# A change to a kernel

A Trainium2 kernel in raw Bass. Each change is traced through the code before it is run; then its result is given, and at the end why.

## The reference

~~~python
import numpy as np
import jax
import jax.numpy as jnp
def _softmax(x, axis=-1):
    return jax.nn.softmax(x, axis=axis)
def _gelu(x):
    return jax.nn.gelu(x, approximate=True)
def _silu(x):
    return jax.nn.silu(x)
def _sigmoid(x):
    return jax.nn.sigmoid(x)
def _layernorm(x, axis=-1, eps=1e-05):
    m = jnp.mean(x, axis=axis, keepdims=True)
    v = jnp.var(x, axis=axis, keepdims=True)
    return (x - m) / jnp.sqrt(v + eps)
def _scatter_add(tgt, idx, src, axis=0):
    return tgt.at[idx].add(src)
def _segment_sum(src, seg, n):
    return jax.ops.segment_sum(src, seg, n)
kernel_name = 'mk_seq_postln_d1_jaxref_r4_b8af93'
def setup_inputs(seed: int=0):
    np.random.seed(seed)
    _w = jnp.asarray
    def _L0_attn_setup():
        import jax, jax.numpy as jnp
        import numpy as np
        OFFSETS = sorted(set(range(0, 33)) | {48, 64, 96, 128, 192, 64, 96, 128, 192, 256, 384})
        B, N, D, H = (2, 512, 256, 16)
        HD = D // H
        def _shift(t, delta, n):
            if delta == 0:
                return t
            if delta >= n:
                return jnp.zeros_like(t)
            return jnp.pad(t[:, :, :n - delta], ((0, 0), (0, 0), (delta, 0), (0, 0)))
        key = jax.random.key(seed)
        ks = jax.random.split(key, 4)
        x = jax.random.normal(ks[0], (B, N, D), jnp.float32)
        Wqkv = jax.random.normal(ks[1], (D, 3 * D), jnp.float32) * D ** (-0.5)
        bqkv = jnp.zeros((3 * D,), jnp.float32)
        Wout = jax.random.normal(ks[2], (D, D), jnp.float32) * D ** (-0.5)
        bout = jnp.zeros((D,), jnp.float32)
        Wgate = jax.random.normal(ks[3], (D, D), jnp.float32) * D ** (-0.5)
        bgate = jnp.full((D,), 2.0, jnp.float32)
        alphas = np.linspace(0.2, 2.0, H, dtype=np.float32)
        deltas = np.log1p(np.asarray(OFFSETS, dtype=np.float32))
        pos_bias = jnp.asarray(-deltas[:, None] * alphas[None, :], jnp.float32)
        return dict(x=x, Wqkv=Wqkv, bqkv=bqkv, Wout=Wout, bout=bout, Wgate=Wgate, bgate=bgate, pos_bias=pos_bias)
    _L0_attn_in = _L0_attn_setup()
    def _L0_ffn_setup():
        import jax, jax.numpy as jnp
        import numpy as np
        B, T, C, E, K, CAP, H = (8, 512, 256, 8, 2, 1024, 1024)
        key = jax.random.key(seed)
        ks = jax.random.split(key, 6)
        s = 0.02
        return {'x': jax.random.normal(ks[0], (B, T, C), jnp.float32), 'rw1': s * jax.random.normal(ks[1], (C, H), jnp.float32), 'rb1': jnp.zeros((H,), jnp.float32), 'rw2': s * jax.random.normal(ks[2], (H, E), jnp.float32), 'rb2': jnp.zeros((E,), jnp.float32), 'ew1': s * jax.random.normal(ks[3], (E, C, H), jnp.float32), 'eb1': jnp.zeros((E, H), jnp.float32), 'ew2': s * jax.random.normal(ks[4], (E, H, C), jnp.float32), 'eb2': jnp.zeros((E, C), jnp.float32)}
    _L0_ffn_in = _L0_ffn_setup()
    _d = {'L0_attn_x': _L0_attn_in['x'], 'L0_attn_Wqkv': _L0_attn_in['Wqkv'], 'L0_attn_bqkv': _L0_attn_in['bqkv'], 'L0_attn_Wout': _L0_attn_in['Wout'], 'L0_attn_bout': _L0_attn_in['bout'], 'L0_attn_Wgate': _L0_attn_in['Wgate'], 'L0_attn_bgate': _L0_attn_in['bgate'], 'L0_attn_pos_bias': _L0_attn_in['pos_bias'], 'L0_ffn_rw1': _L0_ffn_in['rw1'], 'L0_ffn_rb1': _L0_ffn_in['rb1'], 'L0_ffn_rw2': _L0_ffn_in['rw2'], 'L0_ffn_rb2': _L0_ffn_in['rb2'], 'L0_ffn_ew1': _L0_ffn_in['ew1'], 'L0_ffn_eb1': _L0_ffn_in['eb1'], 'L0_ffn_ew2': _L0_ffn_in['ew2'], 'L0_ffn_eb2': _L0_ffn_in['eb2']}
    _x0 = _d['L0_attn_x']
    _d['L0_attn_x'] = jax.random.normal(jax.random.fold_in(jax.random.key(seed), 1), (16, 512, 256), dtype=_x0.dtype)
    del _x0
    return _d
def reference(L0_attn_x, L0_attn_Wqkv, L0_attn_bqkv, L0_attn_Wout, L0_attn_bout, L0_attn_Wgate, L0_attn_bgate, L0_attn_pos_bias, L0_ffn_rw1, L0_ffn_rb1, L0_ffn_rw2, L0_ffn_rb2, L0_ffn_ew1, L0_ffn_eb1, L0_ffn_ew2, L0_ffn_eb2):
    def _L0_attn_ref(x, Wqkv, bqkv, Wout, bout, Wgate, bgate, pos_bias):
        import jax, jax.numpy as jnp
        import numpy as np
        OFFSETS = sorted(set(range(0, 33)) | {48, 64, 96, 128, 192, 64, 96, 128, 192, 256, 384})
        B, N, D, H = (2, 512, 256, 16)
        HD = D // H
        def _shift(t, delta, n):
            if delta == 0:
                return t
            if delta >= n:
                return jnp.zeros_like(t)
            return jnp.pad(t[:, :, :n - delta], ((0, 0), (0, 0), (delta, 0), (0, 0)))
        b, n, d = x.shape
        scale = HD ** (-0.5)
        qkv = x @ Wqkv + bqkv
        q, k, v = jnp.split(qkv, 3, axis=-1)
        q = q.reshape(b, n, H, HD).transpose(0, 2, 1, 3)
        k = k.reshape(b, n, H, HD).transpose(0, 2, 1, 3)
        v = v.reshape(b, n, H, HD).transpose(0, 2, 1, 3)
        scores = jnp.stack([jnp.einsum('bhnd,bhnd->bhn', q, _shift(k, delta, n)) for delta in OFFSETS], axis=-1) * scale
        scores = scores + pos_bias.T[None, :, None, :]
        invalid = jnp.arange(n)[:, None] < jnp.asarray(OFFSETS)[None, :]
        scores = jnp.where(invalid[None, None], -jnp.inf, scores)
        alpha = jax.nn.softmax(scores, axis=-1)
        out = jnp.zeros_like(q)
        for i, delta in enumerate(OFFSETS):
            out = out + alpha[..., i:i + 1] * _shift(v, delta, n)
        flat = out.transpose(0, 2, 1, 3).reshape(b, n, d)
        gate = jax.nn.sigmoid(x @ Wgate + bgate)
        return flat * gate @ Wout + bout
    def _L0_ffn_ref(x, rw1, rb1, rw2, rb2, ew1, eb1, ew2, eb2):
        import jax, jax.numpy as jnp
        import numpy as np
        B, T, C, E, K, CAP, H = (8, 512, 256, 8, 2, 1024, 1024)
        Bx, Tx, Cx = x.shape
        N = Bx * Tx
        logits = jax.nn.relu(x @ rw1 + rb1) @ rw2 + rb2
        vals, ids = jax.lax.top_k(logits, K)
        probs = jax.nn.softmax(vals, axis=-1)
        ids_f = ids.reshape(N * K)
        probs_f = probs.reshape(N * K)
        xr = jnp.repeat(x.reshape(N, Cx), K, axis=0)
        m = jax.nn.one_hot(ids_f, E, dtype=jnp.int32)
        pos = jnp.cumsum(m, axis=0) - 1
        pos_tok = jnp.take_along_axis(pos, ids_f[:, None], axis=1)[:, 0]
        keep = (pos_tok < CAP).astype(x.dtype)
        pos_c = jnp.clip(pos_tok, 0, CAP - 1)
        disp = jnp.zeros((E, CAP, Cx), x.dtype).at[ids_f, pos_c].add(xr * keep[:, None])
        h = jax.nn.relu(jnp.einsum('enc,ech->enh', disp, ew1) + eb1[:, None, :])
        eo = jnp.einsum('enh,ehc->enc', h, ew2) + eb2[:, None, :]
        y = eo[ids_f, pos_c] * (probs_f * keep)[:, None]
        return y.reshape(Bx, Tx, K, Cx).sum(axis=2)
    x = L0_attn_x
    x = _layernorm(x + _L0_attn_ref(x, L0_attn_Wqkv, L0_attn_bqkv, L0_attn_Wout, L0_attn_bout, L0_attn_Wgate, L0_attn_bgate, L0_attn_pos_bias), axis=-1)
    x = _layernorm(x + _L0_ffn_ref(x, L0_ffn_rw1, L0_ffn_rb1, L0_ffn_rw2, L0_ffn_rb2, L0_ffn_ew1, L0_ffn_eb1, L0_ffn_ew2, L0_ffn_eb2), axis=-1)
    return x
_drawn_inputs = setup_inputs
def setup_inputs(seed=0):
    import zlib
    import numpy as np
    out = dict(_drawn_inputs(seed))
    spreads = {'L0_attn_bqkv': (0.0, 0.1),
     'L0_attn_bout': (0.0, 0.1),
     'L0_attn_bgate': (2.0, 0.6),
     'L0_ffn_rb1': (0.0, 0.1),
     'L0_ffn_rb2': (0.0, 0.1),
     'L0_ffn_eb1': (0.0, 0.422),
     'L0_ffn_eb2': (0.0, 0.1)}
    factors = {}
    for name, (base, spread) in spreads.items():
        noise = np.random.default_rng([zlib.crc32(name.encode()), seed]).standard_normal(out[name].shape)
        drawn = base * np.exp(spread * noise) if base else spread * noise
        out[name] = jnp.asarray(drawn.astype(out[name].dtype))
    for name, factor in factors.items():
        out[name] = (out[name] * factor).astype(out[name].dtype)
    return out
~~~

## The kernel

This version passes the check below. Parts that the changes do not touch are left out, as marked.

~~~python
import concourse.bass as bass
from concourse import mybir
from contextlib import ExitStack
FP32 = mybir.dt.float32
F16 = mybir.dt.float16
U32 = mybir.dt.uint32
I32 = mybir.dt.int32
ALU = mybir.AluOpType
ACT = mybir.ActivationFunctionType
AX = mybir.AxisListType
P = 128
B, N, D, H = 16, 512, 256, 16
HD = D // H
TILES = N // P
# ... lines 15 to 18 left out
FAR_STEP = 16
E, CAP, FF = 8, 1024, 1024
# ... lines 21 to 26 stand in the diff
NEG16 = -30000.0
DROPPED = 65536.0
PAIRS = H // 2
STACK = 64
MROW = 3 * HD
KST = MROW + 1
# ... lines 33 to 36 left out
CLEARINGS = 8
# ... lines 38 to 57 left out
POOL_HEADS = (0, 2, 3, 5, 9, 11, 13, 14)
# ... lines 59 to 61 left out
class Apart:
    def __init__(self, eng, passed):
        self.eng, self.passed = eng, passed
    def wait_ge(self, sem, value):
        self.eng.wait_ge(sem, value)
        if not isinstance(value, int):
            self.eng.sem_inc(self.passed, 1)
class Batch:
    def __init__(self, i, c, width=2):
        self.i, self.c, self.width = i, c, width
    def at(self, k, plus=0):
        v = k * self.c + plus
        return v if self.i is None else self.i * (self.width * k) + v
    def half(self, k, plus=0):
        v = k * (self.c // self.width) + plus
        return v if self.i is None else self.i * k + v
    @property
    def par(self):
        return self.c % self.width
    def shift(self, d):
        return Batch(self.i, self.c + d, self.width)
    def in_range(self):
        return self.i is not None or 0 <= self.c < B
def wait(eng, sem, value):
    if not isinstance(value, int) or value > 0:
        eng.wait_ge(sem, value)
# ... lines 88 to 108 left out
    bank, before = GP[FIRST_LOOP, stage, part, k]
    it = n.shift(-AHEAD[stage])
    return bank, it.at(GP_PER, before - FIRST_LOOP * GP_PER)
def run_iterations(eng, name, head, part, tail=None):
# ... lines 113 to 129 left out
    with eng.Fori(FIRST_LOOP // 2, (LAST_LOOP + 1) // 2) as i:
        one(Batch(i, 0))
        one(Batch(i, 1))
    for c in range(LAST_LOOP + 1, B + 2):
        one(Batch(None, c))
# ... lines 135 to 140 stand in the diff
    out_rows = out.rearrange("b n d -> (b n) d")
    def dram(name, shape, dt):
        return nc.dram_tensor(name, shape, dt, kind="Internal").ap()
    bias_vec = dram("bias_vec", (H, P, P + N), FP32)
    near_vec = dram("near_vec", (H, 32, 96), F16)
# ... lines 146 to 161 stand in the diff
def attention(nc, g):
    ctx = ExitStack()
    with ctx:
        def sb(name, shape, dt):
            return ctx.enter_context(nc.sbuf_tensor(name, shape, dt))
        def pb(name, shape, dt):
# ... lines 168 to 174 stand in the diff
        pos_bias = g["pos_bias"]
        score_bias = sb("score_bias", [P, 2, PAIRS, N], FP32)
# ... lines 177 to 186 left out
        wr2 = sb("wr2", [P, HT, 2 * E], F16)
        bqk = sb("bqk", [P, 4], FP32)
        bvg = sb("bvg", [P, 2 * D], FP32)
# ... lines 190 to 198 stand in the diff
        rows32 = sb("rows32", [P, 4, N], FP32)
        qk16 = sb("qk16", [P, 2, 4, N], F16)
        qs = [sb(f"qs{i}", [P, PAIRS, N], F16) for i in range(2)]
        ks = [sb(f"ks{i}", [P, PAIRS, N], F16) for i in range(2)]
# ... lines 203 to 216 left out
        stats = sb("stats", [P, TILES, 6], FP32)
        mv = sb("mv", [P, TILES, 2], FP32)
        veps = sb("veps", [P, TILES], FP32)
# ... lines 220 to 226 stand in the diff
        top = sb("top", [P, TILES, 8], FP32)
        topi = sb("topi", [P, TILES, 8], U32)
        topf = sb("topf", [P, TILES, 2], FP32)
        onehot = sb("onehot", [P, TILES, 2, E], FP32)
        chosen = sb("chosen", [P, TILES, E], F16)
        rpos = sb("rpos", [P, TILES, E], FP32)
        rover = sb("rover", [P, TILES, E], FP32)
# ... lines 234 to 240 stand in the diff
        gp = [pb(f"gp{i}", [P, 512], FP32) for i in range(GP_BANKS)]
        st = [pb(f"st{i}", [P, 512], FP32) for i in range(ST_BANKS)]
        opv = pb("opv", [P, 2, TILES, VW], FP32)
        setup(nc, g, locals())
        sp_passed, dve_passed, pool_passed = sem("sp_passed"), sem("dve_passed"), sem("pool_passed")
# ... lines 246 to 262 left out
        rstd_ready, y_ready = sem("rstd_ready"), sem("y_ready")
        yh_ready, yl_ready, y_stored = sem("yh_ready"), sem("yl_ready"), sem("y_stored")
        hid_lo = sem("hid_lo")
# ... lines 266 to 272 stand in the diff
            return gp[bank]
        def drained(eng, n, stage, part, k):
            bank, before = gp_slot(n, stage, part, k)
            eng.wait_ge(gp_drained[bank], before + 1)
# ... lines 277 to 286 left out
        def split_done(eng, n, h):
            mine = [g for g in range(H) if (g in POOL_HEADS) == (h in POOL_HEADS)]
# ... lines 289 to 296 left out
        block = ctx.enter_context(nc.Block())
        @block.sync
        def _(sync):
            sp = Apart(sync, sp_passed)
            def load_x(n):
                wait(sp, xh_ready, n.at(1))
                wait(sp, xl_ready, n.at(1))
                sync.dma_start(xin[:, :, :], g["x_rows"][bass.ds(n.at(N), N), :].rearrange("(t p) d -> p t d", p=P)).then_inc(x_loaded, 16)
            def head(n, h):
                if not n.in_range():
                    return
# ... lines 308 to 314 stand in the diff
                    if n.i is not None or n.c > 0:
                        drained(sp, n.shift(-1), "outp", "w", 1)
                    sync.dma_start(xres[:, :, :], g["x_rows"][bass.ds(n.at(N), N), :].rearrange("(t p) d -> p t d", p=P)).then_inc(xres_loaded, 16)
            def proj(n, part):
# ... lines 319 to 321 left out
                sp.wait_ge(qk_split, n.at(4, 2 * w + 2))
# ... lines 323 to 355 left out
            def load_tables():
                for e in range(2):
                    for half in range(2):
                        r = STACK * e + 32 * half
                        sync.dma_start(near_mask[r:r + 32, :, :], window(near_vec, e, 31, 32, 64)).then_inc(tables_in, 16)
                    for gg in range(2):
                        sync.dma_start(far_mask[STACK * e:STACK * e + 32, gg, :, :], window(far_vec, e, 31, 32, 32)).then_inc(tables_in, 16)
# ... lines 363 to 372 stand in the diff
                bank, before = gp_slot(n, stage, part, k)
                wait(pe, gp_drained[bank], before)
# ... lines 375 to 387 left out
            def scores(n, h):
                p, e = h // 2, h % 2
                rows = slice(STACK * e, STACK * e + KST)
# ... lines 391 to 438 left out
            def maxp(n, part):
# ... lines 440 to 453 left out
                for e in (range(2) if part[:4] == "near" else (int(part[3]) % 2,)):
# ... lines 455 to 457 left out
                    if part[:4] == "near":
                        i = int(part[4])
                        rows = slice(r0, r0 + (2 if i == 0 else 1) * 32)
# ... lines 461 to 542 left out
            def weights(n, h):
                bank, before = st_slot(n, h, 2)
                act.wait_ge(st_drained[bank], before + 1)
                wait(act, pv_done, n.at(H, h - 1))
                nc.scalar.activation(p16[:, h % 2, 0, :], sc[:, h % 2, :], ACT.Exp)
                nc.scalar.activation(sc[:, h % 2, :], sc[:, h % 2, :], ACT.Exp).then_inc(exp_ready, 1)
            def tail(it, k):
                if head_at(it, k):
                    weights(*head_at(it, k))
                if k % 2 == 1 and head_at(it, k - 2):
                    evacuate_values(*head_at(it, k - 2))
# ... lines 554 to 623 left out
        def _(dve):
# ... lines 625 to 717 left out
            def rank(n, part):
                RS = 12
                def step(k, instruction):
                    instruction.then_inc(r_step, 1)
                    (alone if k == 2 else dve).wait_ge(r_step, n.at(RS, k))
# ... lines 723 to 739 left out
                elif part == "c":
# ... lines 741 to 747 left out
                    dve.wait_ge(r_step, n.at(RS, 6))
                    nc.vector.tensor_scalar(rover[:, :, :], rpos[:, :, :], float(CAP), DROPPED, ALU.is_ge, ALU.mult).then_inc(r_step, 1)
                    gp_done(nc.vector.tensor_tensor(taken[:, :], bank[:, E * TILES:E * (TILES + 1)], taken[:, :], ALU.add), n, "rank", "c", 0)
                    dve.wait_ge(w_step, n.at(2, 2))
                    nc.vector.tensor_tensor(rprob[:, :, 1], rexp[:, :], rprob[:, :, 0], ALU.mult).then_inc(rprob_ready, 1)
                    dve.wait_ge(r_step, n.at(RS, 7))
                    step(8, nc.vector.tensor_tensor(rpos[:, :, :], rpos[:, :, :], rover[:, :, :], ALU.add))
                    step(9, nc.vector.tensor_tensor(rpos[:, :, :], rpos[:, :, :], expert_row[:, :, :], ALU.add))
# ... lines 756 to 769 stand in the diff
                last = nc.vector.memset(near_mask[STACK * e + 32:STACK * e + 64, :, 0:32], NEG16)
            last.then_inc(mask_ready, 1)
            run_iterations(dve, "dve", head, dict(proj=proj, maxp=maxp, gate0=gate, gate=gate, outp=outp, rout=rout, rank=rank))
        @block.gpsimd
        def _(gpsimd):
# ... lines 775 to 800 left out
            def rank(n, part):
                if part[0] == "s":
                    if part == "s0":
                        if n.i is None and n.c == 0:
                            pool.wait_ge(cleared, 16 * CLEARINGS)
                        pool.wait_ge(sidx_ready, n.at(1, 1))
                        pool.wait_ge(yh_ready, n.at(1, 1))
                        pool.wait_ge(yl_ready, n.at(1, 1))
                    t = int(part[1])
                    for k in range(2):
                        nc.gpsimd.indirect_dma_start(
                            out=disp[:, :], out_offset=bass.IndirectOffsetOnAxis(ap=sidx[:, t, k:k + 1], axis=0),
                            in_=y16[:, t, :], in_offset=None, bounds_check=SLOTS - 1, oob_is_err=False).then_inc(scattered, 16)
            def gate(n, part):
                if part == "mul":
                    pool.wait_ge(og_hi, n.at(1, 1))
                    nc.gpsimd.tensor_tensor(og16[:, 1, :, :].rearrange("q t d -> q (t d)"), og[:, :, :].rearrange("q a d -> q (a d)"),
                                            og16[:, 0, :, :].rearrange("q t d -> q (t d)"), ALU.subtract).then_inc(og_lo, 1)
# ... lines 819 to 823 left out
            pool.wait_ge(scattered, 128 * B)
def setup(nc, g, a):
    with ExitStack() as ctx:
        def sem(name):
            return ctx.enter_context(nc.semaphore(name))
        ident, zero_rows = g["ident"], a["y16"]
        bias_vec, near_vec, far_vec, disp, pos_bias = g["bias_vec"], g["near_vec"], g["far_vec"], g["disp"], g["pos_bias"]
# ... lines 831 to 847 left out
        loaded, stored = sem("setup_loaded"), sem("setup_stored")
        hi, lo = sem("setup_hi"), sem("setup_lo")
        base, vec_base, vec_done, biased = sem("setup_base"), sem("vec_base"), sem("vec_done"), sem("setup_biased")
# ... lines 851 to 858 left out
        with nc.Block() as block:
            @block.sync
            def _(sp):
                for dst, src in loads:
                    sp.dma_start(dst, src, allow_slow_non_contiguous=True).then_inc(loaded, 16)
                sp.wait_ge(vec_done, 1)
                for vec, copies, src in ((bias_vec, P, vec_b), (near_vec, 32, vec_n), (far_vec, 32, vec_f)):
                    sp.dma_start(vec, src.unsqueeze(1).to_broadcast([H, copies, vec.shape[2]])).then_inc(stored, 16)
                sp.wait_ge(stored, 48)
            @block.gpsimd
            def _(pool):
# ... lines 870 to 879 left out
                nc.gpsimd.affine_select(out=ident[:, :], in_=ident[:, :], compare_op=ALU.not_equal, fill=1.0,
                                        base=0, pattern=[[-1, P]], channel_multiplier=1)
                nc.gpsimd.affine_select(out=a["before_mat"][:, :], in_=a["before_mat"][:, :], compare_op=ALU.is_gt, fill=0.0,
                                        base=0, pattern=[[1, P]], channel_multiplier=-1).then_inc(base, 1)
                count += 1
                pool.wait_ge(base, count)
                for e in range(2):
                    r = STACK * e
                    for t, rows, c0, blocks in ((a["sel_rest"], slice(r, r + 32), 0, 4), (a["sel_first"], slice(r, r + 32), 32, 3),
                                                (a["sel_first"], slice(r + 32, r + 64), 0, 1)):
                        v = t[rows, c0:c0 + 32 * blocks].rearrange("r (b q) -> r b q", q=32)
                        nc.gpsimd.affine_select(out=v, in_=v, compare_op=ALU.not_equal, fill=1.0, base=0,
                                                pattern=[[0, blocks], [-1, 32]], channel_multiplier=1).then_inc(base, 1)
# ... lines 893 to 901 stand in the diff
                act.wait_ge(loaded, 16 * len(loads))
                for src, h, _ in splits:
                    nc.scalar.activation(h, src, ACT.Copy, scale=WS).then_inc(hi, 1)
                nc.scalar.mul(a["bqk"][:, 0:2], a["bqk"][:, 0:2], HD ** -0.5)
            @block.vector
            def _(dve):
# ... lines 908 to 928 left out
def experts(nc, g):
    ROWS = 512
    GROUPS = CAP // ROWS
    RT = ROWS // P
    with ExitStack() as ctx:
        def sb(name, shape, dt):
# ... lines 935 to 951 stand in the diff
        act_passed = sem("experts_act_passed")
        b1_in, b2_in, w1_in, w2_in = sem("b1_in"), sem("b2_in"), sem("w1_in"), sem("w2_in")
        w1_hi, w1_lo, w2_hi, w2_lo = sem("w1_hi"), sem("w1_lo"), sem("w2_hi"), sem("w2_lo")
        rows_in = [sem(f"rows_in{i}") for i in range(2)]
        tr_full = [sem(f"tr_full{i}") for i in range(2)]
        tr_drained = [sem(f"tr_drained{i}") for i in range(2)]
# ... lines 958 to 964 stand in the diff
                step(Batch(None, c), 1)
            with eng.Fori(1, E // 2 - 1) as i:
                for c in range(2):
                    step(Batch(i, c), 0)
                    step(Batch(i, c), 1)
            for c in range(E - 2, E):
                step(Batch(None, c), 0)
                step(Batch(None, c), 1)
        def nxt(e, gr):
            return (e, 1) if gr == 0 else (e.shift(1), 0)
        def prev(e, gr):
            return (e, 0) if gr == 1 else (e.shift(-1), 1)
        def exists(e):
            return e.i is not None or 0 <= e.c < E
        with nc.Block() as block:
            @block.sync
            def _(sp):
                def load_w1(e):
                    wait(sp, w1_lo, e.at(1))
                    sp.dma_start(w1s[:, :, :], g["ew1"].rearrange("e (c p) n -> p (e c) n", p=P)[:, bass.ds(e.at(CT), CT), :]).then_inc(w1_in, 16)
                def load_w2(e):
                    wait(sp, w2_lo, e.at(1))
# ... lines 987 to 996 stand in the diff
                load_w2(Batch(None, 0))
                load_rows(Batch(None, 0), 1)
                sp.dma_start(b2[:, :, :].rearrange("p e d -> p (e d)"), g["eb2"].rearrange("e d -> (e d)").partition_broadcast(P)).then_inc(b2_in, 16)
                def step(e, gr):
# ... lines 1001 to 1012 stand in the diff
                    pe.wait_ge(rows_in[gr], e.at(16, 16))
                    for i in range(2):
                        wait(pe, tr_drained[i], e.at(2, gr))
# ... lines 1016 to 1049 left out
                def step(e, gr):
                    up_product(e, gr)
                    if exists(nxt(e, gr)[0]):
                        transposes(*nxt(e, gr))
                    if exists(prev(e, gr)[0]):
                        down_product(*prev(e, gr))
# ... lines 1056 to 1062 left out
            def _(act):
                alone = Apart(act, act_passed)
# ... lines 1065 to 1076 left out
                def step(e, gr):
                    wait(alone, dn_full, e.at(4, 2 * gr - 2))
                    for h in range(HT):
                        alone.wait_ge(up_full, e.at(16, 8 * gr + h + 1))
                        wait(alone, h_lo, e.at(16, 8 * gr + h - 1))
                        nc.scalar.activation(h16[:, gr, 0, h, :], up[h % 4][:, :], ACT.Relu, bias=g_b1(e, h), scale=1.0 / WS)
                        nc.scalar.activation(h32[:, h % 2, :], up[h % 4][:, :], ACT.Relu, bias=g_b1(e, h), scale=1.0 / WS).then_inc(up_drained, 1)
                    if exists(nxt(e, gr)[0]):
                        row_evacuation(act, nc.scalar.copy, 1, *nxt(e, gr))
                    if exists(e.shift(1)):
                        (split_w1 if gr == 0 else split_w2)(e.shift(1))
# ... lines 1088 to 1091 left out
            def _(dve):
                def split_w1(e):
                    dve.wait_ge(w1_hi, e.at(1, 1))
                    nc.vector.scalar_tensor_tensor(w1[e.par][:, 1, :, :], w1s[:, :, :], WS, w1[e.par][:, 0, :, :], ALU.mult, ALU.subtract).then_inc(w1_lo, 1)
# ... lines 1096 to 1112 stand in the diff
                    if exists(nxt(e, gr)[0]):
                        row_evacuation(dve, nc.vector.tensor_copy, 0, *nxt(e, gr))
                    if exists(e.shift(1)):
                        (split_w1 if gr == 0 else split_w2)(e.shift(1))
                    if exists(prev(e, gr)[0]):
                        down_evacuation(*prev(e, gr))
                run(dve, step)
                down_evacuation(Batch(None, E - 1), 1)
def combine(nc, g):
    BUFS = 4
    with ExitStack() as ctx:
        def sb(name, shape, dt):
# ... lines 1125 to 1226 stand in the diff
def kernel(**inputs):
    import numpy as _np
# ... lines 1229 to 1241 left out
~~~

## The check

Each version is built for the chip and then run in the instruction-level simulator with its race detector on. The run must end, and the outputs must be finite and agree with the reference within bounds. A version can fail by a data race, a semaphore race, a deadlock, NaN or inf, wrong values, a read of memory that it has not written, or a refusal by the build. The simulator fills memory that was never written with NaN and refuses most reads of bytes that still belong to an earlier tile.

## Change 1, to the kernel above

~~~diff
--- before.py
+++ after.py
@@ -21,6 +21,9 @@
 HT = FF // P
 TOK = B * N
 SLOTS = E * CAP
+TAIL = 8
+ROW = 2 * D + TAIL
+SPARE = N
 LN_EPS = 1e-5
 WS = 64.0
 NEG = -1e30
@@ -135,6 +138,8 @@
 def head_at(it, k):
     n = it.shift(k // H)
     return (n, k % H) if n.in_range() else None
+def tail(rows, dt):
+    return rows[:, :, 2 * D:ROW].bitcast(dt)
 def build(nc, x, Wqkv, bqkv, Wout, bout, Wgate, bgate, pos_bias,
           rw1, rb1, rw2, rb2, ew1, eb1, ew2, eb2, out):
     x_rows = x.rearrange("b n d -> (b n) d")
@@ -146,16 +151,14 @@
     far_vec = dram("far_vec", (H, 32, 64), F16)
     qk_dram = [dram(f"qk_dram{i}", (4, D, N), F16) for i in range(2)]
     m_dram = [dram(f"m_dram{i}", (H, N), F16) for i in range(2)]
-    xln = dram("xln", (TOK, D), FP32)
-    disp = dram("disp", (SLOTS, 2 * D), F16)
-    eo = dram("eo", (SLOTS, D), FP32)
+    xln = dram("xln", (TOK + SPARE, D), FP32)
+    disp = dram("disp", (SLOTS, ROW), F16)
     outer = ExitStack()
     with outer:
         def keep(name, shape, dt):
             return outer.enter_context(nc.sbuf_tensor(name, shape, dt))
         ident = keep("ident", [P, P], F16)
-        gslot = keep("gslot", [P, TOK // P * 2], U32)
-        gweight = keep("gweight", [P, TOK // P * 2], FP32)
+        expert_id = keep("expert_id", [P, E], FP32)
         attention(nc, locals())
         experts(nc, locals())
         combine(nc, locals())
@@ -168,7 +171,7 @@
             return ctx.enter_context(nc.psum_tensor(name, shape, dt))
         def sem(name):
             return ctx.enter_context(nc.semaphore(name))
-        ident, gslot, gweight = g["ident"], g["gslot"], g["gweight"]
+        ident, expert_id = g["ident"], g["expert_id"]
         xln, disp, qk_dram = g["xln"], g["disp"], g["qk_dram"]
         m_dram = g["m_dram"]
         bias_vec, near_vec, far_vec = g["bias_vec"], g["near_vec"], g["far_vec"]
@@ -190,9 +193,9 @@
         bo = sb("bo", [P, D], FP32)
         br1 = sb("br1", [P, HT], FP32)
         br2 = sb("br2", [P, TILES, E], FP32)
-        expert_id = sb("expert_id", [P, E], FP32)
         expert_row = sb("expert_row", [P, TILES, E], FP32)
         taken = sb("taken", [P, E], FP32)
+        token_id = sb("token_id", [P, TILES], FP32)
         xin = sb("xin", [P, TILES, D], FP32)
         x16 = sb("x16", [P, 2, TILES, D], F16)
         featT = sb("featT", [P, 2, CT, N], F16)
@@ -220,7 +223,7 @@
         halfneg = sb("halfneg", [P, TILES], FP32)
         rstd = sb("rstd", [P, TILES], FP32)
         nmr = sb("nmr", [P, TILES], FP32)
-        y16 = sb("y16", [P, TILES, 2 * D], F16)
+        y16 = sb("y16", [P, TILES, ROW], F16)
         hid16 = sb("hid16", [P, 2, HT, N], F16)
         oden = sb("oden", [P, TILES * H, HD], FP32)
         lg = sb("lg", [P, TILES, E], FP32)
@@ -234,7 +237,6 @@
         rprod = sb("rprod", [P, TILES, 2, E], FP32)
         rslot = sb("rslot", [P, TILES, 2], FP32)
         sidx = sb("sidx", [P, TILES, 2], U32)
-        rkeep = sb("rkeep", [P, TILES, 2], FP32)
         rdiff = sb("rdiff", [P, TILES], FP32)
         rexp = sb("rexp", [P, TILES], FP32)
         rprob = sb("rprob", [P, TILES, 2], FP32)
@@ -266,7 +268,7 @@
         r_step, w_step, chosen_ready = sem("r_step"), sem("w_step"), sem("chosen_ready")
         diff_ready, rexp_ready, sidx_ready = sem("diff_ready"), sem("rexp_ready"), sem("sidx_ready")
         scattered, cleared = sem("scattered"), sem("cleared")
-        tables_in, mask_ready = sem("tables_in"), sem("mask_ready")
+        tables_in, mask_ready, spare_in = sem("tables_in"), sem("mask_ready"), sem("spare_in")
         def full(eng, n, stage, part, k):
             bank, before = gp_slot(n, stage, part, k)
             eng.wait_ge(gp_full[bank], before + 1)
@@ -308,7 +310,7 @@
                 if n.i is None and n.c == 0 and 1 <= h <= CLEARINGS:
                     rows = slice((h - 1) * SLOTS // CLEARINGS, h * SLOTS // CLEARINGS)
                     sync.dma_start(disp[rows, :].rearrange("(b p t) d -> p b (t d)", p=P, t=TILES),
-                                   y16[:, :, :].rearrange("p t d -> p (t d)").unsqueeze(1).to_broadcast([P, SLOTS // CLEARINGS // P // TILES, 2 * TILES * D])).then_inc(cleared, 16)
+                                   y16[:, :, :].rearrange("p t d -> p (t d)").unsqueeze(1).to_broadcast([P, SLOTS // CLEARINGS // P // TILES, TILES * ROW])).then_inc(cleared, 16)
                 if h == 0 and n.shift(2).in_range() and not (n.i is None and n.c + 2 >= B):
                     load_x(n.shift(2))
                 if h == 9:
@@ -363,10 +365,12 @@
                 for e in range(2):
                     sync.dma_start(score_bias[:, e, :, :], window(bias_vec, e, P - 1, P, N)).then_inc(tables_in, 16)
             load_x(Batch(None, 0))
+            sync.dma_start(xln[TOK:TOK + SPARE, :], g["x_rows"][0:SPARE, :]).then_inc(spare_in, 16)
             load_tables()
             load_x(Batch(None, 1))
             run_iterations(sync, "sp", head, dict(proj=proj, maxp=maxp, outp=outp))
             sp.wait_ge(y_stored, 16 * B)
+            sp.wait_ge(spare_in, 16)
         @block.tensor
         def _(pe):
             def unit(n, stage, part, k):
@@ -756,14 +760,12 @@
                     step(10, nc.vector.tensor_tensor(rprod[:, :, :, :], onehot[:, :, :, :], rpos[:, :, :].unsqueeze(2).to_broadcast([P, TILES, 2, E]), ALU.mult))
                     step(11, nc.vector.tensor_reduce(rslot[:, :, :], rprod[:, :, :, :], AX.X, ALU.add))
                     wait(dve, scattered, n.at(128))
-                    nc.vector.tensor_copy(sidx[:, :, :], rslot[:, :, :]).then_inc(sidx_ready, 1)
-                    nc.vector.tensor_scalar(gslot[:, bass.ds(n.at(2 * TILES), 2 * TILES)], rslot[:, :, :].rearrange("q t k -> q (t k)"),
-                                            float(SLOTS - 1), None, ALU.min)
-                    nc.vector.tensor_scalar(rkeep[:, :, :], rslot[:, :, :], float(SLOTS), None, ALU.is_lt).then_inc(r_step, 1)
-                    dve.wait_ge(r_step, n.at(RS, 12))
+                    nc.vector.tensor_copy(sidx[:, :, :], rslot[:, :, :])
+                    nc.vector.tensor_copy(tail(y16, U32)[:, :, 0], token_id[:, :])
                     dve.wait_ge(rprob_ready, n.at(1, 1))
-                    nc.vector.tensor_tensor(gweight[:, bass.ds(n.at(2 * TILES), 2 * TILES)], rprob[:, :, :].rearrange("q t k -> q (t k)"),
-                                            rkeep[:, :, :].rearrange("q t k -> q (t k)"), ALU.mult)
+                    nc.vector.tensor_copy(tail(y16, FP32)[:, :, 1:3], rprob[:, :, :])
+                    nc.vector.tensor_copy(tail(y16, FP32)[:, :, 3], topf[:, :, 0]).then_inc(sidx_ready, 1)
+                    nc.vector.tensor_scalar(token_id[:, :], token_id[:, :], float(N), None, ALU.add).then_inc(r_step, 1)
             rprob_ready = sem("rprob_ready")
             dve.wait_ge(tables_in, 160)
             for e in range(2):
@@ -893,9 +895,11 @@
                         count += 1
                         pool.wait_ge(base, count)
                 for e in range(E):
-                    nc.gpsimd.memset(a["expert_id"][:, e:e + 1], float(e))
+                    nc.gpsimd.memset(g["expert_id"][:, e:e + 1], float(e))
                     nc.gpsimd.memset(a["expert_row"][:, :, e:e + 1], float(e * CAP))
                 nc.gpsimd.memset(a["taken"][:, :], 0.0)
+                nc.gpsimd.iota(a["token_id"][:, :], pattern=[[P, TILES]], base=0, channel_multiplier=1, allow_small_or_imprecise_dtypes=True)
+                nc.gpsimd.iota(tail(zero_rows, U32)[:, :, 0], pattern=[[1, TILES]], base=TOK, channel_multiplier=TILES)
                 nc.gpsimd.memset(a["halfneg"][:, :], -0.5)
             @block.scalar
             def _(act):
@@ -935,17 +939,21 @@
             return ctx.enter_context(nc.sbuf_tensor(name, shape, dt))
         def sem(name):
             return ctx.enter_context(nc.semaphore(name))
-        ident, disp, eo = g["ident"], g["disp"], g["eo"]
+        ident, disp, xln, expert_id = g["ident"], g["disp"], g["xln"], g["expert_id"]
         w1s, w2s = sb("w1s", [P, CT, FF], FP32), sb("w2s", [P, HT, D], FP32)
         w1 = [sb(f"w1_{i}", [P, 2, CT, FF], F16) for i in range(2)]
         w2 = [sb(f"w2_{i}", [P, 2, HT, D], F16) for i in range(2)]
         b1 = sb("b1", [P, E, HT], FP32)
         b2 = sb("b2", [P, E, D], FP32)
-        rows = sb("rows", [P, 2, RT, 2 * D], F16)
+        rows = sb("rows", [P, 2, RT, ROW], F16)
         rowsT = sb("rowsT", [P, 2, 2, CT, ROWS], F16)
         h32 = sb("h32", [P, 2, ROWS], FP32)
         h16 = sb("h16", [P, 2, 2, HT, ROWS], F16)
         y = sb("y", [P, 2, RT, D], FP32)
+        place = sb("place", [P, 2, RT], U32)
+        first = sb("first", [P, 2, RT], FP32)
+        second = sb("second", [P, 2, RT], FP32)
+        weight = sb("weight", [P, 2, RT], FP32)
         tr = [ctx.enter_context(nc.psum_tensor(f"tr{i}", [P, 512], FP32)) for i in range(2)]
         up = [ctx.enter_context(nc.psum_tensor(f"up{i}", [P, 512], FP32)) for i in range(4)]
         dn = [ctx.enter_context(nc.psum_tensor(f"dn{i}", [P, 512], FP32)) for i in range(2)]
@@ -958,7 +966,9 @@
         up_full, up_drained = sem("up_full"), sem("up_drained")
         h_lo = sem("h_lo")
         dn_full, dn_drained = sem("dn_full"), sem("dn_drained")
-        y_out = [sem(f"y_out{i}") for i in range(2)]
+        place_ready, w_part, w_ready = sem("place_ready"), sem("w_part"), sem("w_ready")
+        y_ready = sem("expert_y_ready")
+        y_added = [sem(f"y_added{i}") for i in range(2)]
         def run(eng, step):
             for c in range(2):
                 step(Batch(None, c), 0)
@@ -987,10 +997,9 @@
                     sp.dma_start(w2s[:, :, :], g["ew2"].rearrange("e (c p) n -> p (e c) n", p=P)[:, bass.ds(e.at(HT), HT), :]).then_inc(w2_in, 16)
                 def load_rows(e, gr):
                     wait(sp, tr_full[1], e.at(2, gr - 1))
+                    wait(sp, w_ready, e.at(2, gr - 1))
+                    wait(sp, place_ready, e.at(2, gr - 1))
                     sp.dma_start(rows[:, gr, :, :], disp[bass.ds(e.at(CAP, gr * ROWS), ROWS), :].rearrange("(t p) d -> p t d", p=P)).then_inc(rows_in[gr], 16)
-                def store(e, gr):
-                    sp.wait_ge(dn_drained, e.at(4, 2 * gr + 2))
-                    sp.dma_start(eo[bass.ds(e.at(CAP, gr * ROWS), ROWS), :].rearrange("(t p) d -> p t d", p=P), y[:, gr, :, :]).then_inc(y_out[gr], 16)
                 load_rows(Batch(None, 0), 0)
                 load_w1(Batch(None, 0))
                 sp.dma_start(b1[:, :, :], g["eb1"].rearrange("e (h p) -> p e h", p=P), allow_slow_non_contiguous=True).then_inc(b1_in, 16)
@@ -1001,12 +1010,31 @@
                     if exists(e.shift(1)):
                         (load_w1 if gr == 0 else load_w2)(e.shift(1))
                         load_rows(e.shift(1), gr)
+                run(sp, step)
+            @block.gpsimd
+            def _(pool):
+                def places(e, gr):
+                    pool.wait_ge(rows_in[gr], e.at(16, 16))
+                    wait(pool, y_added[gr], e.at(16 * RT))
+                    nc.gpsimd.tensor_copy(place[:, gr, :], tail(rows[:, gr, :, :], U32)[:, :, 0]).then_inc(place_ready, 1)
+                def add(e, gr):
+                    if gr == 0:
+                        for i in range(2):
+                            wait(pool, y_added[i], e.at(16 * RT))
+                    pool.wait_ge(y_ready, e.at(2, gr + 1))
+                    pool.wait_ge(place_ready, e.at(2, gr + 1))
+                    for t in range(RT):
+                        nc.gpsimd.indirect_dma_start(out=xln[:, :], out_offset=bass.IndirectOffsetOnAxis(ap=place[:, gr, t:t + 1], axis=0),
+                                                     in_=y[:, gr, t, :], in_offset=None, bounds_check=TOK + SPARE - 1, oob_is_err=True,
+                                                     compute_op=ALU.add).then_inc(y_added[gr], 16)
+                def step(e, gr):
+                    places(e, gr)
                     if exists(prev(e, gr)[0]):
-                        store(*prev(e, gr))
-                run(sp, step)
-                store(Batch(None, E - 1), 1)
+                        add(*prev(e, gr))
+                run(pool, step)
+                add(Batch(None, E - 1), 1)
                 for i in range(2):
-                    sp.wait_ge(y_out[i], 16 * E)
+                    pool.wait_ge(y_added[i], 16 * RT * E)
             @block.tensor
             def _(pe):
                 def transposes(e, gr):
@@ -1096,17 +1124,34 @@
                 def split_w2(e):
                     dve.wait_ge(w2_hi, e.at(1, 1))
                     nc.vector.scalar_tensor_tensor(w2[e.par][:, 1, :, :], w2s[:, :, :], WS, w2[e.par][:, 0, :, :], ALU.mult, ALU.subtract).then_inc(w2_lo, 1)
+                def weights(e, gr):
+                    dve.wait_ge(rows_in[gr], e.at(16, 16))
+                    mine = expert_id[:, bass.ds(e.at(1), 1)].to_broadcast([P, RT])
+                    kept = tail(rows[:, gr, :, :], FP32)
+                    nc.vector.tensor_tensor(first[:, gr, :], kept[:, :, 3], mine, ALU.is_equal)
+                    nc.vector.tensor_tensor(second[:, gr, :], kept[:, :, 3], mine, ALU.not_equal).then_inc(w_part, 1)
+                    dve.wait_ge(w_part, e.at(4, 2 * gr + 1))
+                    nc.vector.tensor_tensor(first[:, gr, :], first[:, gr, :], kept[:, :, 1], ALU.mult)
+                    nc.vector.tensor_tensor(second[:, gr, :], second[:, gr, :], kept[:, :, 2], ALU.mult).then_inc(w_part, 1)
+                    dve.wait_ge(w_part, e.at(4, 2 * gr + 2))
+                    nc.vector.tensor_tensor(weight[:, gr, :], first[:, gr, :], second[:, gr, :], ALU.add).then_inc(w_ready, 1)
                 def down_evacuation(e, gr):
                     for u in range(2):
                         dve.wait_ge(dn_full, e.at(4, 2 * gr + u + 1))
-                        wait(dve, y_out[gr], e.at(16))
+                        wait(dve, y_added[gr], e.at(16 * RT))
                         nc.vector.scalar_tensor_tensor(y[:, gr, 2 * u:2 * u + 2, :], dn[u][:, :].rearrange("p (t d) -> p t d", t=2), 1.0 / WS,
                                                        b2[:, bass.ds(e.at(1), 1), :].to_broadcast([P, 2, D]), ALU.mult, ALU.add).then_inc(dn_drained, 1)
+                    dve.wait_ge(dn_drained, e.at(4, 2 * gr + 2))
+                    dve.wait_ge(w_ready, e.at(2, gr + 1))
+                    for t in range(RT):
+                        last = nc.vector.tensor_scalar(y[:, gr, t, :], y[:, gr, t, :], weight[:, gr, t:t + 1], None, ALU.mult)
+                    last.then_inc(y_ready, 1)
                 row_evacuation(dve, nc.vector.tensor_copy, 0, Batch(None, 0), 0)
                 split_w1(Batch(None, 0))
                 split_w2(Batch(None, 0))
                 dve.wait_ge(b2_in, 16)
                 def step(e, gr):
+                    weights(e, gr)
                     for h in range(HT):
                         dve.wait_ge(up_drained, e.at(16, 8 * gr + h + 1))
                         nc.vector.tensor_tensor(h16[:, gr, 1, h, :], h32[:, h % 2, :], h16[:, gr, 0, h, :], ALU.subtract).then_inc(h_lo, 1)
@@ -1125,102 +1170,74 @@
             return ctx.enter_context(nc.sbuf_tensor(name, shape, dt))
         def sem(name):
             return ctx.enter_context(nc.semaphore(name))
-        gslot, gweight, xln, eo = g["gslot"], g["gweight"], g["xln"], g["eo"]
-        K2 = 2 * TILES
-        idx, wt = sb("idx", [P, BUFS, K2], U32), sb("wt", [P, BUFS, K2], FP32)
+        xln = g["xln"]
         res = sb("res", [P, BUFS, TILES, D], FP32)
-        got = sb("got", [P, BUFS, K2, D], FP32)
         stats, mv = sb("stats2", [P, BUFS, TILES, 6], FP32), sb("mv2", [P, BUFS, TILES, 2], FP32)
         veps, halfneg = sb("veps2", [P, BUFS, TILES], FP32), sb("halfneg2", [P, TILES], FP32)
-        rstd = sb("rstd2", [P, BUFS, TILES], FP32)
+        rstd, nmr = sb("rstd2", [P, BUFS, TILES], FP32), sb("nmr2", [P, BUFS, TILES], FP32)
         res_in = [sem(f"res_in{i}") for i in range(BUFS)]
-        got_in = [sem(f"got_in{i}") for i in range(BUFS)]
         stored = [sem(f"stored{i}") for i in range(BUFS)]
-        idx_ready, half_ready = sem("idx_ready"), sem("half_ready")
-        dve_passed, pool_passed = sem("combine_dve_passed"), sem("combine_pool_passed")
-        wt_ready, added, c_stats, c_var, c_veps, c_rstd, c_done = (sem(s) for s in ("wt_ready", "added", "c_stats", "c_var", "c_veps", "c_rstd", "c_done"))
-        def run(eng, step):
-            for c in range(BUFS):
-                step(Batch(None, c, BUFS))
-            with eng.Fori(1, B // BUFS - 1) as i:
-                for c in range(BUFS):
-                    step(Batch(i, c, BUFS))
-            for c in range(B - BUFS, B + 2):
-                step(Batch(None, c, BUFS))
+        half_ready = sem("half_ready")
+        c_stats, c_var, c_veps, c_rstd, c_nmr, c_done = (sem(s) for s in ("c_stats", "c_var", "c_veps", "c_rstd", "c_nmr", "c_done"))
         def rows_of(t, n):
-            return t[bass.ds(n.at(N), N), :].rearrange("(t p) d -> p t d", p=P)
+            return t[n * N:(n + 1) * N, :].rearrange("(t p) d -> p t d", p=P)
         with nc.Block() as block:
             @block.sync
             def _(sp):
                 def load(n):
-                    wait(sp, stored[n.par], n.half(16))
-                    sp.dma_start(res[:, n.par, :, :], rows_of(xln, n)).then_inc(res_in[n.par], 16)
+                    b = n % BUFS
+                    if n >= BUFS:
+                        sp.wait_ge(stored[b], 16 * (n // BUFS))
+                    sp.dma_start(res[:, b, :, :], rows_of(xln, n)).then_inc(res_in[b], 16)
                 def store(n):
-                    sp.wait_ge(c_done, n.at(TILES, TILES))
-                    sp.dma_start(rows_of(g["out_rows"], n), res[:, n.par, :, :]).then_inc(stored[n.par], 16)
-                def step(n):
-                    if n.shift(-2).in_range():
-                        store(n.shift(-2))
-                    if n.i is not None or n.c + 2 < B:
-                        load(n.shift(2))
-                for c in range(2):
-                    load(Batch(None, c, BUFS))
-                run(sp, step)
-                for i in range(BUFS):
-                    sp.wait_ge(stored[i], 16 * (B // BUFS))
+                    b = n % BUFS
+                    sp.wait_ge(c_done, TILES * (n + 1))
+                    sp.dma_start(rows_of(g["out_rows"], n), res[:, b, :, :]).then_inc(stored[b], 16)
+                for n in range(BUFS - 1):
+                    load(n)
+                for n in range(B):
+                    if n >= 1:
+                        store(n - 1)
+                    if n + BUFS - 1 < B:
+                        load(n + BUFS - 1)
+                store(B - 1)
+                for b in range(BUFS):
+                    sp.wait_ge(stored[b], 16 * (B // BUFS))
             @block.gpsimd
-            def _(gpsimd):
-                pool = Apart(gpsimd, pool_passed)
+            def _(pool):
                 nc.gpsimd.memset(halfneg[:, :], -0.5).then_inc(half_ready, 1)
                 pool.wait_ge(half_ready, 1)
-                def inverse_deviation(n):
-                    wait(pool, c_rstd, n.at(1))
-                    pool.wait_ge(c_var, n.at(TILES, TILES))
-                    nc.gpsimd.tensor_scalar(veps[:, n.par, :], mv[:, n.par, :, 1], LN_EPS, 0.0, ALU.add, ALU.max).then_inc(c_veps, 1)
-                    pool.wait_ge(c_veps, n.at(1, 1))
-                    nc.gpsimd.tensor_tensor(rstd[:, n.par, :], veps[:, n.par, :], halfneg[:, :], ALU.pow).then_inc(c_rstd, 1)
-                def step(n):
-                    if n.in_range():
-                        wait(pool, added, n.at(K2, -(BUFS - 1) * K2))
-                        nc.gpsimd.tensor_copy(idx[:, n.par, :], gslot[:, bass.ds(n.at(K2), K2)]).then_inc(idx_ready, 1)
-                        pool.wait_ge(idx_ready, n.at(1, 1))
-                        for k in range(K2):
-                            nc.gpsimd.indirect_dma_start(out=got[:, n.par, k, :], out_offset=None, in_=eo[:, :],
-                                                         in_offset=bass.IndirectOffsetOnAxis(ap=idx[:, n.par, k:k + 1], axis=0)).then_inc(got_in[n.par], 16)
-                    if n.shift(-2).in_range():
-                        inverse_deviation(n.shift(-2))
-                run(gpsimd, step)
+                for n in range(B):
+                    b = n % BUFS
+                    pool.wait_ge(c_var, TILES * (n + 1))
+                    if n >= BUFS:
+                        pool.wait_ge(c_done, TILES * (n - BUFS + 1))
+                    nc.gpsimd.tensor_scalar(veps[:, b, :], mv[:, b, :, 1], LN_EPS, 0.0, ALU.add, ALU.max).then_inc(c_veps, 1)
+                    nc.gpsimd.tensor_scalar(nmr[:, b, :], mv[:, b, :, 0], -1.0, 0.0, ALU.mult, ALU.add).then_inc(c_veps, 1)
+                    pool.wait_ge(c_veps, 2 * n + 2)
+                    nc.gpsimd.tensor_tensor(rstd[:, b, :], veps[:, b, :], halfneg[:, :], ALU.pow).then_inc(c_rstd, 1)
+                    pool.wait_ge(c_rstd, n + 1)
+                    nc.gpsimd.tensor_tensor(nmr[:, b, :], nmr[:, b, :], rstd[:, b, :], ALU.mult).then_inc(c_nmr, 1)
             @block.vector
             def _(dve):
-                alone = Apart(dve, dve_passed)
-                def normalise(n):
-                    dve.wait_ge(c_rstd, n.at(1, 1))
+                for n in range(B):
+                    b = n % BUFS
+                    dve.wait_ge(res_in[b], 16 * (n // BUFS + 1))
                     for t in range(TILES):
-                        nc.vector.tensor_scalar(res[:, n.par, t, :], res[:, n.par, t, :], mv[:, n.par, t, 0:1], rstd[:, n.par, t:t + 1],
-                                                ALU.subtract, ALU.mult).then_inc(c_done, 1)
-                def add(n):
-                    nc.vector.tensor_copy(wt[:, n.par, :], gweight[:, bass.ds(n.at(K2), K2)]).then_inc(wt_ready, 1)
-                    dve.wait_ge(wt_ready, n.at(1, 1))
-                    dve.wait_ge(res_in[n.par], n.half(16, 16))
-                    dve.wait_ge(got_in[n.par], n.half(16 * K2, 16 * K2))
-                    for k in range(2):
-                        for t in range(TILES):
-                            if k:
-                                dve.wait_ge(added, n.at(K2, t + 1))
-                            nc.vector.scalar_tensor_tensor(res[:, n.par, t, :], got[:, n.par, 2 * t + k, :], wt[:, n.par, 2 * t + k:2 * t + k + 1],
-                                                           res[:, n.par, t, :], ALU.mult, ALU.add).then_inc(added, 1)
+                        nc.vector.bn_stats(stats[:, b, t, :], res[:, b, t, :]).then_inc(c_stats, 1)
+                    dve.wait_ge(c_stats, TILES * (n + 1))
+                    if n >= BUFS:
+                        dve.wait_ge(c_nmr, n - BUFS + 1)
                     for t in range(TILES):
-                        dve.wait_ge(added, n.at(K2, TILES + t + 1))
-                        nc.vector.bn_stats(stats[:, n.par, t, :], res[:, n.par, t, :]).then_inc(c_stats, 1)
-                    alone.wait_ge(c_stats, n.at(TILES, TILES))
+                        nc.vector.bn_aggr(mv[:, b, t, :], stats[:, b, t, :]).then_inc(c_var, 1)
+            @block.scalar
+            def _(act):
+                for n in range(B):
+                    b = n % BUFS
+                    act.wait_ge(c_nmr, n + 1)
                     for t in range(TILES):
-                        nc.vector.bn_aggr(mv[:, n.par, t, :], stats[:, n.par, t, :]).then_inc(c_var, 1)
-                def step(n):
-                    if n.in_range():
-                        add(n)
-                    if n.shift(-2).in_range():
-                        normalise(n.shift(-2))
-                run(dve, step)
+                        nc.scalar.activation(res[:, b, t, :], res[:, b, t, :], ACT.Identity, bias=nmr[:, b, t:t + 1],
+                                             scale=rstd[:, b, t:t + 1]).then_inc(c_done, 1)
 _INS = ["x", "Wqkv", "bqkv", "Wout", "bout", "Wgate", "bgate", "pos_bias"]
 _FFN = ["rw1", "rb1", "rw2", "rb2", "ew1", "eb1", "ew2", "eb2"]
 _NAMES = [f"L0_attn_{n}" for n in _INS] + [f"L0_ffn_{n}" for n in _FFN]
~~~

### Trace

1. Hunks in order.
   - Constants `TAIL`, `ROW` = 520 and `SPARE` = 512 are added, with a helper `tail`.
   - `xln` gains 512 rows and `disp` rows become 520 fp16. `eo`, `gslot` and `gweight` go, and `expert_id` is kept outside.
   - Attention adds `token_id` and a wider `y16`, and drops `rkeep`. It adds `spare_in` and widens the clearing DMA.
   - Rank c writes four words of `y16` tail. Setup adds two iotas.
   - Experts adds `place`, `first`, `second`, `weight` and a Pool block of accumulating scatters, and the store goes.
   - Combine becomes unrolled: SP loads, VectorE statistics, Pool deviation, ScalarE normalisation.

2. Layout of the tail. `2 * D` = 512 fp16 is byte 1024, and a row is 1040 bytes. Eight fp16 elements are four words: token, two probabilities, first expert. All word starts are multiples of 4. The inner helper `def tail(it, k)` is local to the ScalarE function, so the VectorE lines reach the module-level one as far as the printed lines show.

3. Are the tail bytes written before the clearing DMA reads them? Setup writes word 0 by iota: 8192 + 4p + t. The zeroing of `y16` is in left-out lines, so its engine and order against the iota cannot be read. The clearing has 1024/128/4 = 2 copies of 4·520 elements per partition. Row r of `disp` receives token 8192 + r mod 512, which stays inside `xln`'s 8704 rows.

4. Rank c on VectorE.
   - `wait(dve, scattered, n.at(128))`: batch n issues 4·2 DMAs of 16, so 128 each. At n = 0 there is no wait, at n = 1 it is 128, at n = 15 it is 1920. The old `sidx` and tail have been read by then.
   - For n = 0 the clearing DMA also reads the tail. The tail write follows logits made from `y16`'s main part, whose writer had to be behind `cleared` already. That wait is in left-out lines.
   - `sidx_ready` now rides on the last of four FIFO VectorE copies, so it covers all of them. It waits for `rprob_ready`, which VectorE itself raised earlier, so no cycle arises.

5. Is `r_step` still 12 per batch? Steps up to 11, then the `token_id` update, make 12. The next batch's first step waits for 12(n+1)+1, which also covers the completed `token_id` write before its next read. Token values reach 8191, exact in fp32.

6. `expert_id` is written by setup through `g["expert_id"]`, and experts reads the same tensor. `token_id` is found through attention's locals. The spare rows are filled from x and waited on by `sp.wait_ge(spare_in, 16)`, so the accumulation reads finite data.

7. Expert waits, by count.
   - `load_rows(1, 0)` waits `tr_full[1]` ≥ 1, `w_ready` ≥ 1, `place_ready` ≥ 1: all three readers of `rows` group 0. At (4, 1) they are 8, at (7, 1) they are 14, matching 2e + gr − 1.
   - No later load can raise `rows_in[gr]` before those readers passed their waits.
   - `w_part` rises by 2 per group, so waits 4e+2gr+1 and +2 are right. `weight` group gr is next written after `down_evacuation` of the same group, earlier in VectorE's order, and behind the `w_part` waits of `weights`, whose increments come after those reads.

8. Could Pool, VectorE and SP block each other? Pool at step (e, 0) runs `places(e, 0)`, which needs `y_added[0]` ≥ 64e, raised by `add(e-1, 0)` in step (e-1, 1). `places(e, 1)` needs `y_added[1]` ≥ 64e, raised by `add(e-1, 1)` issued in step (e, 0). `down_evacuation(e, gr)` waits for the same value, already issued. `y_ready` ≥ 2e+gr+1 comes from that evacuation. SP's `w_ready` wait needs only the start of VectorE's step. No cycle.

9. The multiply reads `y` after `dn_drained` ≥ 4e+2gr+2, both evacuations, and `w_ready`. `y_ready` is on the fourth multiply. Rewriting `y[:, gr]` waits for 64e completions, so every DMA source is free.

10. Does the accumulation race? The Trainium skill's DMA page says an accumulate's read and write can be split by another write to the same bytes, and duplicates inside one DMA lose additions. Inside one DMA, 128 rows hold distinct tokens of one expert, or distinct spare rows; the four DMAs of a group differ too. Across experts, a token occurs in two of them, and `add(e, 0)` first waits both `y_added` at 64e.

11. What about (e, 0) against (e, 1)? Real tokens differ, but empty row r and empty row r + 512 name the same spare row. `add(e, 1)` has no explicit wait on `y_added[0]`. In Pool's order, however, step (e+1, 0) runs `places(e+1, 0)` first, whose `wait(pool, y_added[gr], e.at(16 * RT))` demands 64(e+1). That orders experts 0 to 6.

12. For expert 7 there is no such `places`: `add(Batch(None, E - 1), 1)` follows `add(7, 0)` with only `y_ready` ≥ 16 and `place_ready` ≥ 16. The overlap exists only if expert 7 received fewer than 512 rows. The average demand is 16384/8 = 2048 against a cap of 1024, but router biases spread the demand, so a count under 512 is possible, not established. The bytes hit are spare rows never read for output, so values stay right either way.

13. Value of the weight: when word 3 equals e the first probability is used, otherwise the second. Dropped pairs have index ≥ 65536 and are not scattered. Empty rows have probability words 0, giving 0 times finite data. Bias `b2` is inside the product, as in the reference. Sum order differs only in rounding.

14. Combine, by hand.
    - n = 0..2 load first. At n = 1, `store(0)` then `load(4)` waits `stored[0]` ≥ 16. At n = 12, `load(15)` waits `stored[3]` ≥ 48, raised by `store(11)`.
    - VectorE at n = 4 waits `c_nmr` ≥ 1 before rewriting `mv[0]`. Pool waits `c_done` ≥ 4 before rewriting `rstd[0]` and `nmr[0]`.
    - ScalarE waits `c_nmr` ≥ n+1, which follows the statistics, so its in-place write follows their reads. The store waits 4(n+1).
    - `nmr` = −mean·rstd, with `c_veps` ≥ 2n+2 and `c_rstd` ≥ n+1 between dependent Pool operations. `[P, 1]` scale and bias are legal on ScalarE.

15. Operands: the accumulating DMA is issued from Pool, as the DMA page requires, and goes fp32 to fp32. No Pool operand lies in PSUM. SBUF growth is small, while `gslot`, `gweight` and `got` leave.

16. Weighing. Counts, lifetimes and values agree throughout. The riskiest new access is the accumulating scatter into `xln`, closed by the `y_added` waits in `add` and, for the second group, by the one in `places`. The one opening is expert 7's spare rows, dependent on its load. A pass is the likelier forecast, with a data race as the alternative.

Verdict before the run: it passes the check (chance of passing: 62 in 100).

### Result

The version produced NaN or inf.

~~~text
NonfiniteError: y16 has 9 nan elements, 0.013521634615384616%
~~~

## Trying a fix

The message names `y16`: 9 NaN among 9 / 0.00013521634615384616 = 66560 elements, which is 128 × 520, the operand `y16[:, t, :]` of one scatter into `disp`. Rank c has put the fp32 words of `rprob` into the tail with `tail(y16, FP32)[:, :, 1:3]`, but the scatter reads the whole row as fp16. The low half of an fp32 word holds mantissa bits. With bits 10 to 14 all set, about one pattern in 32, it reads as fp16 NaN, or rarely infinity. 128 × 2 low halves give about 8, near the 9 reported. Token numbers and expert numbers give no such half. A repair has to move the mixed record as the words it is. The load into `rows` repeats the slip. Typing `disp` once as `U32` mends every transfer and keeps the full probabilities.

~~~diff
--- before.py
+++ after.py
@@ -153,5 +153,5 @@
     m_dram = [dram(f"m_dram{i}", (H, N), F16) for i in range(2)]
     xln = dram("xln", (TOK + SPARE, D), FP32)
-    disp = dram("disp", (SLOTS, ROW), F16)
+    disp = dram("disp", (SLOTS, ROW // 2), U32)
     outer = ExitStack()
     with outer:
@@ -311,5 +311,5 @@
                     rows = slice((h - 1) * SLOTS // CLEARINGS, h * SLOTS // CLEARINGS)
                     sync.dma_start(disp[rows, :].rearrange("(b p t) d -> p b (t d)", p=P, t=TILES),
-                                   y16[:, :, :].rearrange("p t d -> p (t d)").unsqueeze(1).to_broadcast([P, SLOTS // CLEARINGS // P // TILES, TILES * ROW])).then_inc(cleared, 16)
+                                   y16[:, :, :].bitcast(U32).rearrange("p t d -> p (t d)").unsqueeze(1).to_broadcast([P, SLOTS // CLEARINGS // P // TILES, TILES * ROW // 2])).then_inc(cleared, 16)
                 if h == 0 and n.shift(2).in_range() and not (n.i is None and n.c + 2 >= B):
                     load_x(n.shift(2))
@@ -813,5 +813,5 @@
                         nc.gpsimd.indirect_dma_start(
                             out=disp[:, :], out_offset=bass.IndirectOffsetOnAxis(ap=sidx[:, t, k:k + 1], axis=0),
-                            in_=y16[:, t, :], in_offset=None, bounds_check=SLOTS - 1, oob_is_err=False).then_inc(scattered, 16)
+                            in_=y16[:, t, :].bitcast(U32), in_offset=None, bounds_check=SLOTS - 1, oob_is_err=False).then_inc(scattered, 16)
             def gate(n, part):
                 if part == "mul":
@@ -1000,5 +1000,5 @@
                     wait(sp, w_ready, e.at(2, gr - 1))
                     wait(sp, place_ready, e.at(2, gr - 1))
-                    sp.dma_start(rows[:, gr, :, :], disp[bass.ds(e.at(CAP, gr * ROWS), ROWS), :].rearrange("(t p) d -> p t d", p=P)).then_inc(rows_in[gr], 16)
+                    sp.dma_start(rows[:, gr, :, :].bitcast(U32), disp[bass.ds(e.at(CAP, gr * ROWS), ROWS), :].rearrange("(t p) d -> p t d", p=P)).then_inc(rows_in[gr], 16)
                 load_rows(Batch(None, 0), 0)
                 load_w1(Batch(None, 0))
~~~

Each row stays 1040 bytes, now 260 words on both sides of the clearing, the scatter and the load, so no transfer casts and no semaphore count moves. Compute still reads the feature columns as fp16 and the tail as its own types. A left-out line that uses `disp` as fp16 would break. The first failure came in attention, so experts and combine are probably untried: expert 7's spare rows and the accumulating scatter remain the main risks. Chance of passing: 70 in 100.

The patched version passed the check.

The run confirms that the rows move without complaint as `U32`; the patched version was not run on a chip. The patch only quiets the check: the same bytes move, and fp16 features now travel unchecked in these transfers. "A repair has to move" them as words overstates: two finite fp16 parts per probability could also pass this check, at some loss of precision, though no run tried it. "Typing `disp` once" also took three bitcasts.

## Why change 1 failed

The deciding rule of this check is that a DMA source read as a float type must be finite. It follows from the message together with the passing run. Before the change `y16` held `2 * D` fp16 features and no raw words. The DMA page calls the default operation a memcpy and a cast one between unequal dtypes. Both sides were `F16`, so a chip should carry the bits intact (not run): only the checker objects.

The trace in hindsight. Step 2 states the layout rightly but missed the fault. It laid out "four words: token, two probabilities, first expert" in an fp16 row and tested only alignment, not what those bits mean when `in_=y16[:, t, :]` reads them as `F16`. The printed `y16 = sb("y16", [P, TILES, ROW], F16)` and the probability copy show the clash.

Step 4 followed that copy only for ordering. Step 15 tested dtypes only for the accumulating DMA, never for the scatter into `disp`. Step 16 was therefore wrong to say that expert 7's spare rows are the one opening, and its forecast of a pass was wrong with it.

The opening in step 12, `add(Batch(None, E - 1), 1)` without a wait on `y_added[0]`, is not touched by the patched version. It needs expert 7 to hold fewer than 512 rows and touches only spare rows that the output never uses, and a simulator pass does not settle it.

To carry over. When a change packs fp32 or integer words into a fp16 buffer, reinterpret each half-word as fp16 at every DMA that reads those bytes as fp16: low mantissa halves can form NaN patterns, which this checker reports although a same-dtype copy only moves bytes.
